# A change to a kernel

A Trainium2 kernel in raw Bass. Each change is traced through the code before it is run; then its result is given, and at the end why.

## The kernel

This version passes the check below. Parts that the changes do not touch are left out, as marked.

~~~python
from contextlib import ExitStack
import concourse.bass as bass
from concourse import mybir
F32 = mybir.dt.float32
I32 = mybir.dt.int32
ALU = mybir.AluOpType
ACT = mybir.ActivationFunctionType
X_AXIS = mybir.AxisListType.X
P = 128
EPS = 1e-5
GATE_EPS = 1e-4
EMPTY = 8192.0
def build(nc, t, out):
    B, S, D = t["x"].shape
    E, F, _ = t["L0_ffn_w1"].shape
    R = t["L1_ffn_wg_red"].shape[0]
    TOK = B * S
    TILES = TOK // P
    GT = 4
    G = TILES // GT
    W = GT * D
    FC = F // P
    ST = TILES + E - 1
    U = 6
    TURNS = -(-ST // U)
    WIN = 12
    RW = 2 * D + 4
# ... lines 28 to 31 left out
    tok_rows = [nc.dram_tensor("tok_rows0", [TOK, D], F32, kind="Internal").ap(),
                nc.dram_tensor("tok_rows1", [TOK, RW], F32, kind="Internal").ap()]
    mlp_rows = nc.dram_tensor("mlp_rows", [ST * P, D], F32, kind="Internal").ap()
    with ExitStack() as ctx:
        def sb(name, shape, dt=F32):
            return ctx.enter_context(nc.sbuf_tensor(name, shape, dt))
        def sem(name):
            return ctx.enter_context(nc.semaphore(name))
        X = sb("X", [P, TOK])
        ctxT = sb("ctxT", [P, TOK])
        WT = [[sb(f"WT{l}{m}", [P, D]) for m in "qkv"] for l in range(2)]
        bias_qk = sb("bias_qk", [P, 4])
        bias_v = sb("bias_v", [P, 2, D])
        W1 = [sb(f"W1_{l}", [P, E * F]) for l in range(2)]
        W2 = [sb(f"W2_{l}", [P, E * F]) for l in range(2)]
# ... lines 47 to 51 left out
        ident, ones = sb("ident", [P, P]), sb("ones", [P, P])
        before = sb("before", [P, P])
        iota_e = sb("iota_e", [P, E])
        iota_p = sb("iota_p", [P, P])
        iota_s = sb("iota_s", [P, ST])
        iota_w = sb("iota_w", [P, TURNS, WIN])
        token1 = sb("token1", [P, TILES])
# ... lines 59 to 64 left out
        ctx_raw = [sb(f"ctx_raw{i}", [P, GT, D]) for i in range(2)]
        xn = [sb(f"xn{i}", [P, GT, D]) for i in range(2)]
        xnT = [sb(f"xnT{i}", [P, W]) for i in range(2)]
        qT = [sb(f"qT{i}", [P, W]) for i in range(2)]
        kT = [sb(f"kT{i}", [P, W]) for i in range(2)]
# ... lines 70 to 73 left out
        xn2 = [sb(f"xn2{i}", [P, GT, D]) for i in range(2)]
# ... lines 75 to 86 left out
        rdg = [sb(f"rdg{i}", [P, GT]) for i in range(2)]
        ymlp = [sb(f"ymlp{i}", [P, W]) for i in range(2)]
        LG = sb("LG", [P, TILES, E])
        top = sb("top", [P, TILES])
        alpha = sb("alpha", [P, TILES])
        gl, gs = sb("gl", [P, GT, E]), sb("gs", [P, GT, E])
        gm, gd = sb("gm", [P, GT]), sb("gd", [P, GT])
        hit = sb("hit", [P, TILES, E])
        first = sb("first", [P, TILES])
        oh = sb("oh", [P, E, TILES])
        cum = sb("cum", [P, E, TILES])
        ones_et = sb("ones_et", [P, E * TILES])
        cnt, ends = sb("cnt", [P, E]), sb("ends", [P, E])
        tf, ti = sb("tf", [P, E]), sb("ti", [P, E], I32)
        tcnt, tend, off = sb("tcnt", [P, E]), sb("tend", [P, E]), sb("off", [P, E])
        slot_f = sb("slot_f", [P, TILES])
        slot = sb("slot", [P, TILES], I32)
        hi_i, lo_i = sb("hi_i", [P, TILES], I32), sb("lo_i", [P, TILES], I32)
        hi, lo = sb("hi", [P, TILES]), sb("lo", [P, TILES])
        in_lo = [sb(f"in_lo{i}", [P, P]) for i in range(4)]
        in_hi = [sb(f"in_hi{i}", [P, ST]) for i in range(4)]
        ge = sb("ge", [1, TURNS * WIN, E])
        eid_f, eid = sb("eid_f", [1, TURNS * WIN]), sb("eid", [1, TURNS * WIN], I32)
        inv_f, src_f, dst_f = sb("inv_f", [P, ST]), sb("src_f", [P, ST]), sb("dst_f", [P, ST])
        src, dst = sb("src", [P, ST], I32), sb("dst", [P, ST], I32)
        rows = [b[:, :, :].rearrange("p j d -> p (j d)") for b in (*v, *xn, *xn2)]
        rT = [sb(f"rT{i}", [P, P]) for i in range(3)]
        hb = [qT[0], qT[1], kT[0]]
        hT = [kT[1], xnT[0], xnT[1]]
        yb = [sb(f"yb{i}", [P, D]) for i in range(3)]
        ob = [sb(f"ob{i}", [P, D]) for i in range(3)]
        bank = [ctx.enter_context(nc.psum_tensor(f"bank{i}", [P, 512], F32)) for i in range(8)]
        pC, pS, pT, pK, pV, pP, pQ, pO = bank
        pL = pS[:, GT * S:GT * S + GT * E]
        pX, pH, pHT, pY = bank[0], bank[1:4], bank[4:7], bank[7]
        s_const = sem("s_const")
        s_wload = [sem(f"s_wload{i}") for i in range(5)]
        s_ident = sem("s_ident")
        s_bias = sem("s_bias")
        s_small = sem("s_small")
        s_l1w = sem("s_l1w")
        s_wt = sem("s_wt")
        s_wtc = sem("s_wtc")
        s_gate = sem("s_gate")
        s_tanh = sem("s_tanh")
        s_in = [sem(f"s_in{i}") for i in range(2)]
        s_cT, s_cTc = sem("s_cT"), sem("s_cTc")
        s_stA, s_pin, s_pow = sem("s_stA"), sem("s_pin"), sem("s_pow")
        s_xn, s_xT, s_xTc = sem("s_xn"), sem("s_xT"), sem("s_xTc")
        s_q, s_qc, s_k, s_kc, s_v, s_vc = (sem(n) for n in ("s_q", "s_qc", "s_k", "s_kc", "s_v", "s_vc"))
        s_sc, s_max, s_exp, s_rd, s_prn = (sem(n) for n in ("s_sc", "s_max", "s_exp", "s_rd", "s_prn"))
        s_nm, s_nmB, s_hat = sem("s_nm"), sem("s_nmB"), sem("s_hat")
        s_pT, s_pTc, s_pv, s_x1 = (sem(n) for n in ("s_pT", "s_pTc", "s_pv", "s_x1"))
        s_xn2, s_x2T, s_x2Tc, s_lg, s_lgc = (sem(n) for n in ("s_xn2", "s_x2T", "s_x2Tc", "s_lg", "s_lgc"))
        s_gsub, s_gexp, s_score = sem("s_gsub"), sem("s_gexp"), sem("s_score")
        s_store = [sem(f"s_store{i}") for i in range(2)]
        s_yback = [sem(f"s_yback{i}") for i in range(2)]
        s_x2 = sem("s_x2")
        s_dve = sem("s_dve")
        s_cnt, s_pfx, s_hilo, s_lo, s_invm, s_src, s_eid = (
            sem(n) for n in ("s_cnt", "s_pfx", "s_hilo", "s_lo", "s_invm", "s_src", "s_eid"))
        s_aexp, s_azs = sem("s_aexp"), sem("s_azs")
        s_row_in = [[sem(f"s_row_in{l}{i}") for i in range(6)] for l in range(2)]
        s_rt, s_rtc, s_h, s_hb, s_ht, s_hTc, s_y, s_yb = (
            sem(n) for n in ("s_rt", "s_rtc", "s_h", "s_hb", "s_ht", "s_hTc", "s_y", "s_yb"))
        s_out = [sem(f"s_out{i}") for i in range(3)]
        s_scat = [sem(f"s_scat{i}") for i in range(3)]
        s_y1 = sem("s_y1")
        N_CONST = 14
        POWS = G + 3
        block = ctx.enter_context(nc.Block())
        def n(l, g):
            return l * G + g + 1
        def cols(g):
            return slice(g * W, (g + 1) * W)
        def tiles3(ap):
            return ap.rearrange("p (j d) -> p j d", j=GT)
        def each_step(l, step):
            for i in range(-2, G + 3):
                step(i)
        def wait_group(eng, semaphore, l, g):
            if n(l, g) >= 1:
                eng.wait_ge(semaphore, n(l, g))
        def waits_stored(eng, l, z):
            stored = z // 2 * 16 if l == 0 else (G // 2 + z // 2 * 2) * 16
            if stored:
                eng.wait_ge(s_store[z % 2], stored)
        def each_tile(eng, lead, tail, step, with_experts=False):
            experts = load_experts(eng, 0) if with_experts else None
            for s in range(-lead, U):
                step(s // U, s % U, lambda k: experts[s + k + 1])
            with eng.Fori(1, ST // U) as q:
                experts_q = load_experts(eng, q) if with_experts else None
                for r in range(U):
                    step(q, r, lambda k: experts_q[r + k + 1])
            last = ST // U
            experts = load_experts(eng, last) if with_experts else None
            for s in range(last * U, ST + tail):
                step(s // U, s % U, lambda k: experts[s - last * U + k + 1])
        def ahead(q, r, k):
            return q + (r + k) // U, (r + k) % U
        def num(q, r):
            return U * q + r
        def load_experts(eng, q):
            return nc.values_load_multi_w_load_instructions(
                eid[0:1, bass.ds(q * WIN, WIN)], engines=[eng.engine], min_val=0, max_val=E - 1,
                skip_runtime_bounds_check_because="route() counts at most E - 1 ends, clamped by a min")[1]
        def third(q, r):
            return U // 3 * q + r // 3
        def valid(q, r):
            return not isinstance(q, int) or 0 <= num(q, r) < ST
        def has_before(l, q, r, k):
            return l == 1 or not isinstance(q, int) or num(q, r) >= k
        @block.sync
        def _(sp):
            def load_group(g):
                for dst_ap, rows_ap in ((tiles3(X[:, cols(g)]), x_rows), (ctx_raw[g % 2][:, :, :], ctx_rows)):
                    sp.dma_start(dst_ap, rows_ap[g * GT * P:(g + 1) * GT * P, :].rearrange("(j p) d -> p j d", p=P)
                                 ).then_inc(s_in[g % 2], 16)
# ... lines 206 to 219 left out
            def store_rows(l, g):
                sp.wait_ge(s_hat, n(l, g))
                to = tok_rows[l][g * GT * P:(g + 1) * GT * P, :].rearrange("(j p) d -> p j d", p=P)
                if l == 0:
                    sp.dma_start(to, hat[g % 2][:, :, 0:D]).then_inc(s_store[g % 2], 16)
                else:
                    sp.wait_ge(s_score, g + 1)
                    sp.dma_start(to[:, :, 0:D + 4], hat[g % 2][:, :, :]).then_inc(s_store[g % 2], 16)
                    sp.dma_start(to[:, :, D + 4:RW], tiles3(X[:, cols(g)])).then_inc(s_store[g % 2], 16)
            for g in range(2, G + 4):
                if g < G:
                    sp.wait_ge(s_cT, g - 1)
                    load_group(g)
                if g == 3:
                    sp.dma_start(W1[1][:, :].rearrange("p (e c d) -> p e c d", e=E, c=FC),
                                 t["L0_ffn_w1"].rearrange("e (c p) d -> p e c d", p=P)).then_inc(s_wload[1], 16)
                if g == 4:
                    sp.dma_start(W2[1][:, :].rearrange("p (e f) -> p e f", e=E),
                                 t["L0_ffn_w2"].rearrange("e p f -> p e f")).then_inc(s_wload[2], 16)
                if g == 5:
                    sp.dma_start(B1[:, :], t["L0_ffn_b1"].rearrange("e f -> (e f)").partition_broadcast(P)
                                 ).then_inc(s_wload[3], 16)
                    for l in range(2):
                        sp.dma_start(B2[l][:, :], t[f"L{l}_ffn_b2"].rearrange("e d -> (e d)").partition_broadcast(P)
                                     ).then_inc(s_wload[3], 16)
                if g >= 4:
                    store_rows(0, g - 4)
            sp.wait_ge(s_wt, 2 + 2 * E)
            sp.dma_start(W1[1][:, :].rearrange("p (e f) -> p e f", e=E),
                         t["L1_ffn_w1"].rearrange("e d f -> d e f")).then_inc(s_l1w, 16)
            sp.dma_start(W2[1][:, :].rearrange("p (e c d) -> p e c d", e=E, c=FC),
                         t["L1_ffn_w2"].rearrange("e (c p) d -> p e c d", p=P)).then_inc(s_l1w, 16)
            def store_mlp(q, r, _):
                q, r = ahead(q, r, -1)
                if not valid(q, r):
                    return
                sp.wait_ge(s_yb, num(q, r) + 1)
                sp.dma_start(mlp_rows[bass.ds((num(q, r)) * P, P), :], yb[r % 3][:, :]).then_inc(s_out[r % 3], 16)
            each_tile(sp, 0, 1, store_mlp)
            sp.wait_ge(s_hb, ST)
            sp.dma_start(B1[:, :], t["L1_ffn_b1"].rearrange("e f -> (e f)").partition_broadcast(P)
                         ).then_inc(s_wload[3], 16)
            for g in range(G):
                store_rows(1, g)
            for r in range(3):
                sp.wait_ge(s_scat[r], 16 * (ST // 3))
        @block.gpsimd
        def _(pool):
            pool.memset(ident[:, :], 0.0).then_inc(s_ident, 1)
            pool.memset(minus_half[:, :], -0.5).then_inc(s_const, 1)
            pool.wait_ge(s_ident, 1)
# ... lines 271 to 273 left out
            def rsqrt(l, i):
                pool.wait_ge(s_pin, l * POWS + i + 3)
                wait_group(pool, s_xn, l, min(i, G - 1))
                wait_group(pool, s_hat, l, i - 3)
                wait_group(pool, s_xn2, 0, i - 3 if l == 0 else G - 1)
                pool.tensor_tensor(pout[i % 2][:, :], pin[i % 2][:, :], minus_half[:, :], ALU.pow
                                   ).then_inc(s_pow, 1)
# ... lines 281 to 303 left out
            def norm_probs(l, g):
                pool.wait_ge(s_exp, n(l, g))
                pool.wait_ge(s_rd, n(l, g))
                if n(l, g) > 2:
                    pool.wait_ge(s_pT, n(l, g) - 2)
                pool.tensor_tensor(prn[g % 2][:, :, :], pr[g % 2][:, :, :],
                                   rdg[g % 2][:, :].unsqueeze(2).to_broadcast([P, GT, S]), ALU.mult
                                   ).then_inc(s_prn, 1)
            def mlp_norm(i):
                z = i - 2
                waits_stored(pool, 0, z)
                pool.wait_ge(s_pow, i + 2)
                for j in range(GT):
                    ins = pool.tensor_scalar(hat[z % 2][:, j, 0:D], X[:, z * W + j * D:z * W + (j + 1) * D],
                                             mvB[z % 2][:, j, 0:1], pout[(i - 1) % 2][:, 2 * GT + j:2 * GT + j + 1],
                                             ALU.subtract, ALU.mult)
                ins.then_inc(s_hat, 1)
            def gather_back(g):
                if g >= 2:
                    pool.wait_ge(s_stA, g - 1)
                for j in range(GT):
                    pool.indirect_dma_start(ymlp[g % 2][:, j * D:(j + 1) * D], None, mlp_rows,
                                            bass.IndirectOffsetOnAxis(ap=slot[:, g * GT + j:g * GT + j + 1], axis=0),
                                            bounds_check=ST * P - 1, oob_is_err=False
                                            ).then_inc(s_yback[g % 2], 16)
            def attention(l):
                def step(i):
                    if l == 0 and 0 <= i - 2 < G:
                        mlp_norm(i)
                    if 0 <= i < G:
                        norm_probs(l, i)
                    if i <= G and (l, i) != (0, -2):
                        rsqrt(l, i)
                    if l == 1 and i + 4 < G and i >= -2:
                        gather_back(i + 4)
                each_step(l, step)
            def gather(l, s):
                if s >= 6:
                    pool.wait_ge(s_rt if l == 0 else s_yb, l * ST + s - 5)
                pool.indirect_dma_start(rows[s % 6][:, 0:(D, RW)[l]], None, tok_rows[l],
                                        bass.IndirectOffsetOnAxis(ap=src[:, s:s + 1], axis=0),
                                        bounds_check=TOK - 1, oob_is_err=False).then_inc(s_row_in[l][s % 6], 16)
            def scatter(s):
                pool.wait_ge(s_yb, ST + s + 1)
                pool.indirect_dma_start(out_rows, bass.IndirectOffsetOnAxis(ap=dst[:, s:s + 1], axis=0),
                                        ob[s % 3][:, :], None,
                                        bounds_check=TOK - 1, oob_is_err=False).then_inc(s_scat[s % 3], 16)
            for l in range(2):
                attention(l)
                pool.wait_ge(s_src, l + 1)
                for h in range(2):
                    pool.wait_ge(s_store[h], 16 * (1 + 2 * l) * (G // 2))
                for s in range(ST + 6 * l):
                    if s < ST:
                        gather(l, s)
                    if l == 1 and s >= 6:
                        scatter(s - 6)
                if l == 0:
                    for r in range(3):
                        pool.wait_ge(s_out[r], 16 * (ST // 3))
                    gather_back(0)
                    gather_back(1)
        @block.scalar
        def _(act):
            act.dma_start(WT[0][0][:, :], t["L0_xattn_Wq"]).then_inc(s_wload[0], 16)
            act.dma_start(WT[0][1][:, :], t["L0_xattn_Wk"]).then_inc(s_wload[0], 16)
            act.dma_start(WT[0][2][:, :], t["L0_xattn_Wv"]).then_inc(s_wload[0], 16)
            for m in range(3):
                act.dma_start(WT[1][m][:, :], t[f"L1_xattn_W{'qkv'[m]}"]).then_inc(s_wload[0], 16)
            for l in range(2):
                act.wait_ge(s_wt, l + 1)
                for m in range(3):
                    ins = act.copy(WT[l][m][:, :], bank[6 + l][:, m * D:(m + 1) * D])
                ins.then_inc(s_wtc, 1)
            act.wait_ge(s_bias, 16 * 8)
            act.activation(tanh_g[:, :], graw[:, :], ACT.Tanh).then_inc(s_tanh, 1)
            def attention(l):
                def step(i):
                    a, b, c, z = i - 1, i + 1, i + 2, i - 2
                    if 0 <= a < G:
                        act.wait_ge(s_pT, n(l, a))
                        wait_group(act, s_pv, l, a - 2)
                        if n(l, a) <= 2:
                            act.wait_ge(s_const, N_CONST)
                        pP3 = pP[0:S, :].rearrange("p (j c) -> p j c", j=GT)
                        for h in range(2):
                            part = slice(h * S, (h + 1) * S)
                            ins = act.copy(prT[a % 2][part, :, part], pP3[:, :, part])
                        ins.then_inc(s_pTc, 1)
                    if 0 <= b < G:
                        act.wait_ge(s_nm, n(l, b))
                        wait_group(act, s_xT, l, b - 2)
                        for j in range(GT):
                            ins = act.activation(xn[b % 2][:, j, :], X[:, b * W + j * D:b * W + (j + 1) * D],
                                                 ACT.Identity, bias=nmA[i % 2][:, j:j + 1],
                                                 scale=pout[(i - 1) % 2][:, j:j + 1])
# ... lines 400 to 411 left out
                    if 0 <= b < G:
                        act.wait_ge(s_xT, n(l, b))
                        wait_group(act, s_q, l, b - 2)
                        act.copy(xnT[b % 2][:, :], pT[:, :]).then_inc(s_xTc, 1)
                    if 0 <= b < G:
                        act.wait_ge(s_k, n(l, b))
                        act.activation(kT[b % 2][:, :], pK[:, :], ACT.Identity,
                                       bias=bias_qk[:, 2 * l + 1:2 * l + 2]).then_inc(s_kc, 1)
                    if 0 <= z < G and l == 1:
                        act.wait_ge(s_nmB, z + 1)
# ... lines 422 to 427 left out
                        ins.then_inc(s_hat, 1)
                    if 0 <= z < G and l == 0:
                        act.wait_ge(s_x2T, n(l, z))
                        wait_group(act, s_lg, l, z - 2)
                        act.copy(xn2T[z % 2][:, :], pC[:, :]).then_inc(s_x2Tc, 1)
                    if 0 <= b < G:
                        act.wait_ge(s_q, n(l, b))
                        act.activation(qT[b % 2][:, :], pQ[:, :], ACT.Identity,
                                       bias=bias_qk[:, 2 * l:2 * l + 1]).then_inc(s_qc, 1)
                    if 0 <= z < G and l == 1:
                        act.wait_ge(s_x2T, n(l, z))
                        wait_group(act, s_lg, l, z - 2)
                        act.copy(xn2T[z % 2][:, :], pC[:, :]).then_inc(s_x2Tc, 1)
                    if 0 <= c < G and l == 0:
                        act.wait_ge(s_cT, c + 1)
                        act.copy(ctxT[:, cols(c)], pC[:, :]).then_inc(s_cTc, 1)
                each_step(l, step)
            def mlp(l):
                func = ACT.Relu if l == 0 else ACT.Gelu
                def step(q, r, expert):
                    q2, r2 = ahead(q, r, 2)
                    if l == 1 and valid(q2, r2):
                        act.wait_ge(s_rt, ST + num(q2, r2) + 1)
                        act.wait_ge(s_h, ST + num(q2, r2) - 2)
                        act.copy(rT[r2 % 3][:, :], pX[:, 0:P]).then_inc(s_rtc, 1)
                    if valid(q, r):
                        act.wait_ge(s_ht, l * ST + num(q, r) + 1)
                        if has_before(l, q, r, 3):
                            act.wait_ge(s_y, l * ST + num(q, r) - 2)
                        act.activation(hT[r % 3][:, :], pHT[r % 3][:, :], func).then_inc(s_hTc, 1)
                each_tile(act, 2, 0, step)
            attention(0)
            for k in range(2 * E):
                act.wait_ge(s_wt, 2 + k + 1)
                to = W1[0] if k < E else W2[0]
                act.copy(to[:, (k % E) * F:(k % E + 1) * F], bank[1 + k % 2][:, :]).then_inc(s_wtc, 1)
            act.wait_ge(s_azs, 1)
            act.activation(alpha[:, :], top[:, :], ACT.Exp, scale=-1.0).then_inc(s_aexp, 1)
            mlp(0)
            attention(1)
            mlp(1)
        @block.vector
        def _(dve):
            chain = [0]
            def link(ins):
                chain[0] += 1
                ins.then_inc(s_dve, 1)
                dve.wait_ge(s_dve, chain[0])
            def mark(ins):
                chain[0] += 1
                ins.then_inc(s_dve, 1)
                return chain[0]
            dve.memset(pin[0][:, :], 1.0)
            link(dve.memset(pin[1][:, :], 1.0))
            def gate_norms():
                dve.wait_ge(s_small, 16 * 5)
                link(dve.tensor_tensor(wg_sq[:, :], wg_raw[:, :], wg_raw[:, :], ALU.mult))
                link(dve.reduce_sum(wg_ss[:, :], wg_sq[:, :], X_AXIS))
                dve.tensor_scalar(wg_ss[:, :], wg_ss[:, :], GATE_EPS ** 2, None, ALU.max).then_inc(s_gate, 1)
            def gate_unit():
                dve.wait_ge(s_gate, 2)
                dve.tensor_scalar(wg_u[:, :], wg_raw[:, :], wg_r[:, :], None, ALU.mult).then_inc(s_gate, 1)
            def gate_weights():
                dve.wait_ge(s_gate, 4)
                dve.tensor_copy(gateT[0][:, :], bank[7][:, 0:E])
                dve.tensor_copy(ln_gT[:, :], bank[7][:, E:2 * E])
                dve.tensor_copy(ln_bT[:, :], bank[7][:, 2 * E:3 * E])
                dve.tensor_copy(wg_uT[:, :], bank[7][0:R, 3 * E:4 * E]).then_inc(s_gate, 1)
            def gate_product():
                dve.wait_ge(s_gate, 6)
                dve.tensor_copy(gateT[1][:, :], bank[7][:, 4 * E:5 * E]).then_inc(s_gate, 1)
            def bn(g):
                for j in range(GT):
                    ins = dve.bn_stats(bn6[:, j, :], X[:, g * W + j * D:g * W + (j + 1) * D])
                return mark(ins)
            def aggregate(g, mv):
                for j in range(GT):
                    ins = dve.bn_aggr(mv[g % 2][:, j, :], bn6[:, j, :])
                return mark(ins)
            def attention(l):
                scale = D ** -0.5 if l == 0 else 1.0
                def step(i):
# ... lines 510 to 526 left out
                    if 0 <= i + 1 < G:
                        b = i + 1
                        wait_group(dve, s_xn, l, b - 2)
                        dve.scalar_tensor_tensor(nmA[i % 2][:, :], mvA[b % 2][:, :, 0], -1.0, po[:, 0:GT],
                                                 ALU.mult, ALU.mult).then_inc(s_nm, 1)
                    if 0 <= z < G and l == 1:
                        wait_group(dve, s_hat, l, z - 2)
                        dve.scalar_tensor_tensor(nmB[i % 2][:, :], mvB[z % 2][:, :, 0], -1.0, po[:, GT:2 * GT],
                                                 ALU.mult, ALU.mult).then_inc(s_nmB, 1)
                    if 0 <= c < G and l == 0:
                        dve.wait_ge(s_dve, taken)
# ... lines 538 to 551 left out
                    if 0 <= i < G:
                        dve.wait_ge(s_dve, maxima)
                        dve.tensor_scalar(nmx[:, :], mx[:, :], -scale, None, ALU.mult).then_inc(s_max, 1)
                    if 0 <= c < G and l == 1:
                        dve.wait_ge(s_stA, c + 1)
                        taken = bn(c)
                    if l == 1 and 0 <= y:
                        dve.wait_ge(s_dve, gate_max)
                        dve.tensor_tensor(gl[:, :, :], lg, gm[:, :].unsqueeze(2).to_broadcast([P, GT, E]),
                                          ALU.subtract).then_inc(s_gsub, 1)
                    if 0 <= c < G:
                        dve.wait_ge(s_dve, taken)
# ... lines 564 to 575 left out
                    if 0 <= a < G:
                        dve.wait_ge(s_pv, n(l, a))
                        dve.tensor_tensor(X[:, cols(a)], X[:, cols(a)], pO[:, :], ALU.add).then_inc(s_x1, 1)
                        dve.wait_ge(s_x1, n(l, a))
                        taken = bn(a)
# ... lines 581 to 609 left out
                    if 0 <= z < G and l == 0:
                        dve.wait_ge(s_xn2, z + 1)
                        dve.wait_ge(s_hat, z + 1)
                        dve.scalar_tensor_tensor(tiles3(X[:, cols(z)]), xn2[z % 2][:, :, :], tanh_g[:, 2:3],
                                                 tiles3(X[:, cols(z)]), ALU.mult, ALU.add).then_inc(s_x2, 1)
                    if (l, i) == (0, -1):
                        gate_norms()
# ... lines 617 to 627 left out
            def route(l):
                dve.wait_ge(s_lgc, n(l, G - 1))
                ins = dve.reduce_max(top[:, :], LG[:, :, :], X_AXIS)
                if l == 0:
                    ins.then_inc(s_azs, 1)
                    dve.wait_ge(s_azs, 1)
                else:
                    link(ins)
                te = [P, TILES, E]
                link(dve.tensor_tensor(hit[:, :, :], LG[:, :, :], top[:, :].unsqueeze(2).to_broadcast(te), ALU.is_equal))
                link(dve.tensor_tensor(hit[:, :, :], hit[:, :, :], iota_e[:, :].unsqueeze(1).to_broadcast(te), ALU.mult))
                link(dve.tensor_reduce(first[:, :], hit[:, :, :], X_AXIS, ALU.min))
                link(dve.tensor_tensor(oh[:, :, :].rearrange("p e t -> p t e"), first[:, :].unsqueeze(2).to_broadcast(te),
                                       iota_e[:, :].unsqueeze(1).to_broadcast(te), ALU.is_equal))
                dve.reduce_sum(cnt[:, :], oh[:, :, :], X_AXIS).then_inc(s_cnt, 1)
                link(dve.tensor_tensor_scan(cum[:, :, :].rearrange("p e t -> p (e t)"), ones_et[:, :],
                                            oh[:, :, :].rearrange("p e t -> p (e t)"), 0.0, ALU.mult, ALU.add))
                dve.wait_ge(s_pfx, l + 1)
                link(dve.tensor_scalar(tf[:, :], bank[0][:, E:2 * E], float(P - 1), None, ALU.add))
                link(dve.tensor_copy(ti[:, :], tf[:, :]))
                link(dve.tensor_scalar(ti[:, :], ti[:, :], 7, None, ALU.logical_shift_right))
                link(dve.tensor_copy(tcnt[:, :], ti[:, :]))
                link(dve.tensor_tensor_scan(tend[:, :], ones_et[:, 0:E], tcnt[:, :], 0.0, ALU.mult, ALU.add))
                link(dve.tensor_tensor(ends[:, :], tend[:, :], tcnt[:, :], ALU.subtract))
                link(dve.tensor_scalar(ends[:, :], ends[:, :], float(P), -1.0, ALU.mult, ALU.add))
                link(dve.tensor_tensor(off[:, :], ends[:, :], bank[0][:, 0:E], ALU.add))
                link(dve.tensor_tensor(ends[:, :], cum[:, :, TILES - 1], cnt[:, :], ALU.subtract))
                link(dve.tensor_tensor(off[:, :], off[:, :], ends[:, :], ALU.subtract))
                et = [P, E, TILES]
                link(dve.tensor_tensor(cum[:, :, :], cum[:, :, :], off[:, :].unsqueeze(2).to_broadcast(et), ALU.add))
                link(dve.tensor_tensor(cum[:, :, :], cum[:, :, :], oh[:, :, :], ALU.mult))
                link(dve.reduce_sum(slot_f[:, :], cum[:, :, :].rearrange("p e t -> p t e"), X_AXIS))
                link(dve.tensor_copy(slot[:, :], slot_f[:, :]))
                dve.tensor_scalar(hi_i[:, :], slot[:, :], 7, None, ALU.logical_shift_right)
                link(dve.tensor_scalar(lo_i[:, :], slot[:, :], P - 1, None, ALU.bitwise_and))
                dve.tensor_copy(hi[:, :], hi_i[:, :])
                dve.tensor_copy(lo[:, :], lo_i[:, :]).then_inc(s_hilo, 1)
                dve.wait_ge(s_hilo, l + 1)
                for tt in range(TILES):
                    if l * TILES + tt >= 4:
                        dve.wait_ge(s_invm, l * TILES + tt - 3)
                    dve.tensor_scalar(in_lo[tt % 4][:, :], iota_p[:, :], lo[:, tt:tt + 1], None, ALU.is_equal)
                    dve.tensor_scalar(in_hi[tt % 4][:, :], iota_s[:, :], hi[:, tt:tt + 1], token1[:, tt:tt + 1],
                                      ALU.is_equal, ALU.mult).then_inc(s_lo, 1)
                we = [1, TURNS * WIN, E]
                link(dve.tensor_tensor(ge[:, :, :], iota_w[0:1, :, :].rearrange("p q k -> p (q k)").unsqueeze(2).to_broadcast(we),
                                       tend[0:1, :].unsqueeze(1).to_broadcast(we), ALU.is_ge))
                link(dve.reduce_sum(eid_f[:, :], ge[:, :, :], X_AXIS))
                link(dve.tensor_scalar(eid_f[:, :], eid_f[:, :], float(E - 1), None, ALU.min))
                dve.tensor_copy(eid[:, :], eid_f[:, :]).then_inc(s_eid, 1)
                dve.wait_ge(s_invm, (l + 1) * TILES)
                link(dve.tensor_copy(inv_f[:, :], bank[3][:, 0:ST]))
                link(dve.tensor_scalar(src_f[:, :], inv_f[:, :], -1.0, 0.0, ALU.add, ALU.max))
                if l == 1:
                    link(dve.tensor_scalar(dst_f[:, :], inv_f[:, :], 0.0, EMPTY, ALU.is_equal, ALU.mult))
                    link(dve.tensor_tensor(dst_f[:, :], dst_f[:, :], src_f[:, :], ALU.add))
                    link(dve.tensor_copy(dst[:, :], dst_f[:, :]))
                dve.tensor_copy(src[:, :], src_f[:, :]).then_inc(s_src, 1)
                if l == 0:
                    dve.wait_ge(s_aexp, 1)
                    link(dve.tensor_scalar(alpha[:, :], alpha[:, :], 1.0, None, ALU.add))
                    link(dve.reciprocal(alpha[:, :], alpha[:, :]))
                    link(dve.tensor_scalar(alpha[:, :], alpha[:, :], tanh_g[:, 2:3], None, ALU.mult))
            def mlp(l):
                base = l * ST
                dve.wait_ge(s_eid, l + 1)
                dve.wait_ge(s_wload[3], 48 + 16 * l)
                def step(q, r, expert):
                    q2, r2 = ahead(q, r, 2)
                    q1, r1 = ahead(q, r, 1)
                    q0, rp = ahead(q, r, -1)
                    if l == 0 and valid(q2, r2):
                        ev = expert(2)
                        dve.wait_ge(s_rt, num(q2, r2) + 1)
                        if has_before(0, q2, r2, 3):
                            dve.wait_ge(s_h, num(q2, r2) - 2)
                        dve.tensor_scalar(rT[r2 % 3][:, :], pX[:, 0:P], ln_gT[:, bass.ds(ev, 1)],
                                          ln_bT[:, bass.ds(ev, 1)], ALU.mult, ALU.add).then_inc(s_rtc, 1)
                    if valid(q1, r1):
                        ev = expert(1)
                        dve.wait_ge(s_h, base + num(q1, r1) + 1)
                        if has_before(l, q1, r1, 3):
                            dve.wait_ge(s_ht, base + num(q1, r1) - 2)
                        dve.tensor_tensor(hb[r1 % 3][:, :], pH[r1 % 3][:, :], B1[:, bass.ds(ev * F, F)], ALU.add
                                          ).then_inc(s_hb, 1)
                    if valid(q0, rp):
                        ev = expert(-1)
                        dve.wait_ge(s_y, base + num(q0, rp) + 1)
                        if l == 0:
                            if has_before(0, q0, rp, 3):
                                dve.wait_ge(s_out[rp % 3], 16 * third(q0, rp))
                            dve.tensor_tensor(yb[rp % 3][:, :], pY[:, 0:D], B2[l][:, bass.ds(ev * D, D)], ALU.add
                                              ).then_inc(s_yb, 1)
                        else:
                            if has_before(0, q0, rp, 3):
                                dve.wait_ge(s_scat[rp % 3], 16 * third(q0, rp))
                            link_y(dve.tensor_tensor(yb[rp % 3][:, :], pY[:, 0:D], B2[l][:, bass.ds(ev * D, D)], ALU.add),
                                   num(q0, rp) + 1)
                            dve.scalar_tensor_tensor(ob[rp % 3][:, :], yb[rp % 3][:, :], rows[rp][:, D:D + 1],
                                                     rows[rp][:, D + 4:RW], ALU.mult, ALU.add).then_inc(s_yb, 1)
                def link_y(ins, value):
                    ins.then_inc(s_y1, 1)
                    dve.wait_ge(s_y1, value)
                each_tile(dve, 2, 1, step, with_experts=True)
# ... lines 732 to 738 left out
        def _(pe):
            def tile_of(ap, j, w=D):
                return ap[:, j * w:(j + 1) * w]
            def transpose_ctx(g):
                pe.wait_ge(s_in[g % 2], 32 * (g // 2 + 1))
                if g >= 1:
                    pe.wait_ge(s_cTc, g)
                for j in range(GT):
                    ins = pe.transpose(tile_of(pC, j), ctx_raw[g % 2][:, j, :], ident[:, :])
                ins.then_inc(s_cT, 1)
            pe.wait_ge(s_ident, 2)
            pe.wait_ge(s_wload[0], 96)
            for l in range(2):
                for m in range(3):
                    ins = pe.transpose(bank[6 + l][:, m * D:(m + 1) * D], WT[l][m][:, :], ident[:, :])
                ins.then_inc(s_wt, 1)
            def gate_weights():
                pe.wait_ge(s_small, 16 * 5)
                pe.wait_ge(s_gate, 3)
                for m in range(3):
                    pe.transpose(bank[7][:, m * E:(m + 1) * E], raw_small[:, m, :], ident[0:E, 0:E])
                pe.transpose(bank[7][0:R, 3 * E:4 * E], wg_u[:, :], ident[0:E, 0:E]).then_inc(s_gate, 1)
            def gate_product():
                pe.wait_ge(s_gate, 5)
                pe.matmul(bank[7][:, 4 * E:5 * E], wg_red[:, :], wg_uT[:, :], start=True, stop=True).then_inc(s_gate, 1)
            def attention(l):
                wq, wk, wv = (w[:, :] for w in WT[l])
                def step(i):
                    a, b, c, y, z = i - 1, i + 1, i + 2, i - 3, i - 2
                    if 0 <= a < G:
                        pe.wait_ge(s_prn, n(l, a))
                        wait_group(pe, s_pTc, l, a - 1)
                        for j in range(GT):
                            ins = pe.transpose(pP[0:S, j * P:(j + 1) * P], prn[a % 2][:, j, :], ident[:, :])
                        ins.then_inc(s_pT, 1)
                    if 0 <= i < G:
                        pe.wait_ge(s_kc, n(l, i))
                        pe.wait_ge(s_qc, n(l, i))
                        wait_group(pe, s_exp, l, i - 1)
                        wait_group(pe, s_lgc, l, y - 1)
                        for j in range(GT):
                            for h in range(2):
                                at = j * P + h * S
                                ins = pe.matmul(pS[h * S:(h + 1) * S, j * S:(j + 1) * S], qT[i % 2][:, at:at + S],
                                                kT[i % 2][:, at:at + S], start=True, stop=True)
                        ins.then_inc(s_sc, 1)
                    if 0 <= y:
# ... lines 786 to 791 left out
                    if 0 <= b < G:
                        if l == 0:
                            pe.wait_ge(s_cTc, b + 1)
                        if n(l, b) == 1:
                            pe.wait_ge(s_wtc, 2)
                        wait_group(pe, s_kc, l, b - 1)
                        pe.matmul(pK[:, :], wk, ctxT[:, cols(b)], start=True, stop=True).then_inc(s_k, 1)
                    if (l, i) == (0, 1):
                        gate_product()
# ... lines 801 to 822 left out
                    if 0 <= i < G:
                        wait_group(pe, s_vc, l, i - 1)
                        for j in range(GT):
                            ins = pe.matmul(tile_of(pV, j), tile_of(ctxT[:, cols(i)], j), wv, start=True, stop=True)
                        ins.then_inc(s_v, 1)
                    if 0 <= b < G:
                        pe.wait_ge(s_xTc, n(l, b))
                        wait_group(pe, s_qc, l, b - 1)
                        pe.matmul(pQ[:, :], wq, xnT[b % 2][:, :], start=True, stop=True).then_inc(s_q, 1)
                    if 0 <= z < G and l == 1:
                        pe.wait_ge(s_hat, n(1, z))
                        wait_group(pe, s_x2Tc, 1, z - 1)
                        for j in range(GT):
                            ins = pe.transpose(tile_of(pC, j), hat[z % 2][:, j, 0:D], ident[:, :])
                        ins.then_inc(s_x2T, 1)
                    if 0 <= c < G and l == 0:
                        if z >= 0:
                            pe.wait_ge(s_x2Tc, z + 1)
                        transpose_ctx(c)
                    if (l, i) == (0, 0):
                        gate_weights()
                each_step(l, step)
            def route(l):
                pe.wait_ge(s_cnt, l + 1)
                pe.matmul(bank[0][:, 0:E], before[:, :], cnt[:, :], start=True, stop=True)
                pe.matmul(bank[0][:, E:2 * E], ones[:, :], cnt[:, :], start=True, stop=True).then_inc(s_pfx, 1)
                if l == 0:
                    pe.wait_ge(s_wload[1], 16)
                    pe.wait_ge(s_wload[2], 16)
                    for k in range(2 * E):
                        if k >= 2:
                            pe.wait_ge(s_wtc, 2 + k - 1)
                        raw = W1[1] if k < E else W2[1]
                        for c in range(FC):
                            col = (k % E) * F + c * P
                            ins = pe.transpose(bank[1 + k % 2][:, c * P:(c + 1) * P], raw[:, col:col + P], ident[:, :])
                        ins.then_inc(s_wt, 1)
                for tt in range(TILES):
                    pe.wait_ge(s_lo, l * TILES + tt + 1)
                    pe.matmul(bank[3][:, 0:ST], in_lo[tt % 4][:, :], in_hi[tt % 4][:, :],
                              start=(tt == 0), stop=(tt == TILES - 1)).then_inc(s_invm, 1)
                if l == 0:
                    pe.wait_ge(s_wtc, 2 + 2 * E)
                else:
                    pe.wait_ge(s_l1w, 32)
            def mlp(l):
                base = l * ST
                pe.wait_ge(s_eid, l + 1)
                pe.wait_ge(s_src, l + 1)
                def step(q, r, expert):
                    q2, r2 = ahead(q, r, 2)
                    q1, r1 = ahead(q, r, 1)
                    q0, rp = ahead(q, r, -1)
                    if valid(q2, r2):
                        pe.wait_ge(s_row_in[l][r2], 16 * (q2 + 1))
                        if has_before(l, q2, r2, 1):
                            pe.wait_ge(s_rtc, base + num(q2, r2))
                        pe.transpose(pX[:, 0:P], rows[r2][:, 0:D], ident[:, :]).then_inc(s_rt, 1)
                    if valid(q1, r1):
                        ev = expert(1)
                        pe.wait_ge(s_rtc, base + num(q1, r1) + 1)
                        if has_before(l, q1, r1, 3):
                            pe.wait_ge(s_hb, base + num(q1, r1) - 2)
                        pe.matmul(pH[r1 % 3][:, :], rT[r1 % 3][:, :], W1[l][:, bass.ds(ev * F, F)],
                                  start=True, stop=True).then_inc(s_h, 1)
                    if valid(q, r):
                        pe.wait_ge(s_hb, base + num(q, r) + 1)
                        if has_before(l, q, r, 3):
                            pe.wait_ge(s_hTc, base + num(q, r) - 2)
                        for c in range(FC):
                            ins = pe.transpose(pHT[r % 3][:, c * P:(c + 1) * P], hb[r % 3][:, c * P:(c + 1) * P], ident[:, :])
                        ins.then_inc(s_ht, 1)
                    if valid(q0, rp):
                        ev = expert(-1)
                        pe.wait_ge(s_hTc, base + num(q0, rp) + 1)
                        if has_before(l, q0, rp, 1):
                            pe.wait_ge(s_yb, base + num(q0, rp))
                        for c in range(FC):
                            ins = pe.matmul(pY[:, 0:D], hT[rp % 3][:, c * P:(c + 1) * P],
                                            W2[l][:, bass.ds(ev * F + c * P, P)],
                                            start=(c == 0), stop=(c == FC - 1))
                        ins.then_inc(s_y, 1)
                each_tile(pe, 2, 1, step, with_experts=True)
# ... lines 906 to 911 left out
_INS = ["x", "ctx_1024", "g_xattn", "g_ffn",
# ... lines 913 to 916 left out
def kernel(**inputs):
# ... lines 918 to 923 left out
    for name in _INS:
        a = _np.ascontiguousarray(inputs[name])
        arrays[f"in_{name}_dram"] = a
        args[name] = nc.dram_tensor(f"in_{name}_dram", a.shape, _mybir.dt.from_np(a.dtype), kind="ExternalInput").ap()
    out = nc.dram_tensor("out_0_dram", tuple(inputs["x"].shape), _mybir.dt.float32, kind="ExternalOutput").ap()
# ... lines 929 to 932 left out
~~~

## The check

Each version is built for the chip and then run in the instruction-level simulator with its race detector on. The run must end, and the outputs must be finite and agree with the reference within bounds. A version can fail by a data race, a semaphore race, a deadlock, NaN or inf, wrong values, a read of memory that it has not written, or a refusal by the build. The simulator fills memory that was never written with NaN and refuses most reads of bytes that still belong to an earlier tile. The race detector takes semaphore waits and drains, with what follows from them, as order. Queue order serves between TensorE's matmuls and transposes, except in the row-tile case below; on another engine it does not order a compute instruction's write after an earlier compute instruction's read, whatever the distance. It also counts as data races, when nothing orders them, two engines on one PSUM bank and 32-partition quadrant, reads included; two matmuls from different row tiles of one tiling mode into one bank and quadrant; and two Pool instructions in which different Q7 cores both read or both write the same 16 partitions, the cores being counted from each operand's start partition. A wait on an engine's compute instruction covers its earlier compute instructions. Most reads of SBUF or PSUM bytes last written under another tensor's name are refused, padding included.

## Change 1, to the kernel above

~~~diff
--- before.py
+++ after.py
@@ -103,8 +103,10 @@
         slot = sb("slot", [P, TILES], I32)
         hi_i, lo_i = sb("hi_i", [P, TILES], I32), sb("lo_i", [P, TILES], I32)
         hi, lo = sb("hi", [P, TILES]), sb("lo", [P, TILES])
-        in_lo = [sb(f"in_lo{i}", [P, P]) for i in range(4)]
-        in_hi = [sb(f"in_hi{i}", [P, ST]) for i in range(4)]
+        in_lo = [*[b[:, :, :] for b in (*xn, *xn2)], *[b[:, :].rearrange("p (j d) -> p j d", j=GT) for b in (*qT, *kT)]]
+        HT = 8
+        in_hi = [b[:, 0:HT * ST].rearrange("p (j s) -> p j s", j=HT) for b in
+                 (*[c[:, :, :].rearrange("p j d -> p (j d)") for c in ctx_raw], *[y[:, :] for y in ymlp])]
         ge = sb("ge", [1, TURNS * WIN, E])
         eid_f, eid = sb("eid_f", [1, TURNS * WIN]), sb("eid", [1, TURNS * WIN], I32)
         inv_f, src_f, dst_f = sb("inv_f", [P, ST]), sb("src_f", [P, ST]), sb("dst_f", [P, ST])
@@ -143,6 +145,7 @@
         s_yback = [sem(f"s_yback{i}") for i in range(2)]
         s_x2 = sem("s_x2")
         s_dve = sem("s_dve")
+        s_eqhi, s_inhi = sem("s_eqhi"), sem("s_inhi")
         s_cnt, s_pfx, s_hilo, s_lo, s_invm, s_src, s_eid = (
             sem(n) for n in ("s_cnt", "s_pfx", "s_hilo", "s_lo", "s_invm", "s_src", "s_eid"))
         s_aexp, s_azs = sem("s_aexp"), sem("s_azs")
@@ -337,6 +340,11 @@
                     if l == 1 and i + 4 < G and i >= -2:
                         gather_back(i + 4)
                 each_step(l, step)
+            def route(l):
+                for k in range(TILES // HT):
+                    pool.wait_ge(s_eqhi, l * TILES // HT + k + 1)
+                    pool.tensor_tensor(in_hi[k], in_hi[k], token1[:, k * HT:(k + 1) * HT].unsqueeze(2
+                                       ).to_broadcast([P, HT, ST]), ALU.mult).then_inc(s_inhi, 1)
             def gather(l, s):
                 if s >= 6:
                     pool.wait_ge(s_rt if l == 0 else s_yb, l * ST + s - 5)
@@ -350,6 +358,7 @@
                                         bounds_check=TOK - 1, oob_is_err=False).then_inc(s_scat[s % 3], 16)
             for l in range(2):
                 attention(l)
+                route(l)
                 pool.wait_ge(s_src, l + 1)
                 for h in range(2):
                     pool.wait_ge(s_store[h], 16 * (1 + 2 * l) * (G // 2))
@@ -377,6 +386,11 @@
                 ins.then_inc(s_wtc, 1)
             act.wait_ge(s_bias, 16 * 8)
             act.activation(tanh_g[:, :], graw[:, :], ACT.Tanh).then_inc(s_tanh, 1)
+            def copy_weights(part):
+                for k in range(part * E // 2, (part + 1) * E // 2):
+                    act.wait_ge(s_wt, 2 + k + 1)
+                    to = W1[0] if k < E else W2[0]
+                    act.copy(to[:, (k % E) * F:(k % E + 1) * F], (pK, pQ)[k % 2][:, :]).then_inc(s_wtc, 1)
             def attention(l):
                 def step(i):
                     a, b, c, z = i - 1, i + 1, i + 2, i - 2
@@ -441,6 +455,8 @@
                     if 0 <= c < G and l == 0:
                         act.wait_ge(s_cT, c + 1)
                         act.copy(ctxT[:, cols(c)], pC[:, :]).then_inc(s_cTc, 1)
+                    if l == 0 and i >= G - 1:
+                        copy_weights(i - (G - 1))
                 each_step(l, step)
             def mlp(l):
                 func = ACT.Relu if l == 0 else ACT.Gelu
@@ -457,10 +473,6 @@
                         act.activation(hT[r % 3][:, :], pHT[r % 3][:, :], func).then_inc(s_hTc, 1)
                 each_tile(act, 2, 0, step)
             attention(0)
-            for k in range(2 * E):
-                act.wait_ge(s_wt, 2 + k + 1)
-                to = W1[0] if k < E else W2[0]
-                act.copy(to[:, (k % E) * F:(k % E + 1) * F], bank[1 + k % 2][:, :]).then_inc(s_wtc, 1)
             act.wait_ge(s_azs, 1)
             act.activation(alpha[:, :], top[:, :], ACT.Exp, scale=-1.0).then_inc(s_aexp, 1)
             mlp(0)
@@ -642,16 +654,16 @@
                 dve.reduce_sum(cnt[:, :], oh[:, :, :], X_AXIS).then_inc(s_cnt, 1)
                 link(dve.tensor_tensor_scan(cum[:, :, :].rearrange("p e t -> p (e t)"), ones_et[:, :],
                                             oh[:, :, :].rearrange("p e t -> p (e t)"), 0.0, ALU.mult, ALU.add))
+                link(dve.tensor_tensor(ends[:, :], cum[:, :, TILES - 1], cnt[:, :], ALU.subtract))
+                link(dve.tensor_scalar(ends[:, :], ends[:, :], 1.0, None, ALU.add))
                 dve.wait_ge(s_pfx, l + 1)
                 link(dve.tensor_scalar(tf[:, :], bank[0][:, E:2 * E], float(P - 1), None, ALU.add))
                 link(dve.tensor_copy(ti[:, :], tf[:, :]))
                 link(dve.tensor_scalar(ti[:, :], ti[:, :], 7, None, ALU.logical_shift_right))
                 link(dve.tensor_copy(tcnt[:, :], ti[:, :]))
                 link(dve.tensor_tensor_scan(tend[:, :], ones_et[:, 0:E], tcnt[:, :], 0.0, ALU.mult, ALU.add))
-                link(dve.tensor_tensor(ends[:, :], tend[:, :], tcnt[:, :], ALU.subtract))
-                link(dve.tensor_scalar(ends[:, :], ends[:, :], float(P), -1.0, ALU.mult, ALU.add))
-                link(dve.tensor_tensor(off[:, :], ends[:, :], bank[0][:, 0:E], ALU.add))
-                link(dve.tensor_tensor(ends[:, :], cum[:, :, TILES - 1], cnt[:, :], ALU.subtract))
+                link(dve.tensor_tensor(off[:, :], tend[:, :], tcnt[:, :], ALU.subtract))
+                link(dve.scalar_tensor_tensor(off[:, :], off[:, :], float(P), bank[0][:, 0:E], ALU.mult, ALU.add))
                 link(dve.tensor_tensor(off[:, :], off[:, :], ends[:, :], ALU.subtract))
                 et = [P, E, TILES]
                 link(dve.tensor_tensor(cum[:, :, :], cum[:, :, :], off[:, :].unsqueeze(2).to_broadcast(et), ALU.add))
@@ -663,12 +675,16 @@
                 dve.tensor_copy(hi[:, :], hi_i[:, :])
                 dve.tensor_copy(lo[:, :], lo_i[:, :]).then_inc(s_hilo, 1)
                 dve.wait_ge(s_hilo, l + 1)
-                for tt in range(TILES):
-                    if l * TILES + tt >= 4:
-                        dve.wait_ge(s_invm, l * TILES + tt - 3)
-                    dve.tensor_scalar(in_lo[tt % 4][:, :], iota_p[:, :], lo[:, tt:tt + 1], None, ALU.is_equal)
-                    dve.tensor_scalar(in_hi[tt % 4][:, :], iota_s[:, :], hi[:, tt:tt + 1], token1[:, tt:tt + 1],
-                                      ALU.is_equal, ALU.mult).then_inc(s_lo, 1)
+                for g in range(G):
+                    if g % 2 == 0:
+                        wide = [P, HT, ST]
+                        dve.tensor_tensor(in_hi[g // 2], iota_s[:, :].unsqueeze(1).to_broadcast(wide),
+                                          hi[:, g * GT:g * GT + HT].unsqueeze(2).to_broadcast(wide), ALU.is_equal
+                                          ).then_inc(s_eqhi, 1)
+                    cols4 = slice(g * GT, (g + 1) * GT)
+                    dve.tensor_tensor(in_lo[g], iota_p[:, :].unsqueeze(1).to_broadcast([P, GT, P]),
+                                      lo[:, cols4].unsqueeze(2).to_broadcast([P, GT, P]), ALU.is_equal
+                                      ).then_inc(s_lo, 1)
                 we = [1, TURNS * WIN, E]
                 link(dve.tensor_tensor(ge[:, :, :], iota_w[0:1, :, :].rearrange("p q k -> p (q k)").unsqueeze(2).to_broadcast(we),
                                        tend[0:1, :].unsqueeze(1).to_broadcast(we), ALU.is_ge))
@@ -676,7 +692,7 @@
                 link(dve.tensor_scalar(eid_f[:, :], eid_f[:, :], float(E - 1), None, ALU.min))
                 dve.tensor_copy(eid[:, :], eid_f[:, :]).then_inc(s_eid, 1)
                 dve.wait_ge(s_invm, (l + 1) * TILES)
-                link(dve.tensor_copy(inv_f[:, :], bank[3][:, 0:ST]))
+                link(dve.tensor_copy(inv_f[:, :], pV[:, 0:ST]))
                 link(dve.tensor_scalar(src_f[:, :], inv_f[:, :], -1.0, 0.0, ALU.add, ALU.max))
                 if l == 1:
                     link(dve.tensor_scalar(dst_f[:, :], inv_f[:, :], 0.0, EMPTY, ALU.is_equal, ALU.mult))
@@ -761,6 +777,20 @@
             def gate_product():
                 pe.wait_ge(s_gate, 5)
                 pe.matmul(bank[7][:, 4 * E:5 * E], wg_red[:, :], wg_uT[:, :], start=True, stop=True).then_inc(s_gate, 1)
+            def transpose_weights(part):
+                if part == 0:
+                    pe.wait_ge(s_wload[1], 16)
+                    pe.wait_ge(s_wload[2], 16)
+                    pe.wait_ge(s_kc, G)
+                    pe.wait_ge(s_qc, G)
+                for k in range(part * E // 2, (part + 1) * E // 2):
+                    if k >= 2:
+                        pe.wait_ge(s_wtc, 2 + k - 1)
+                    raw = W1[1] if k < E else W2[1]
+                    for c in range(FC):
+                        col = (k % E) * F + c * P
+                        ins = pe.transpose((pK, pQ)[k % 2][:, c * P:(c + 1) * P], raw[:, col:col + P], ident[:, :])
+                    ins.then_inc(s_wt, 1)
             def attention(l):
                 wq, wk, wv = (w[:, :] for w in WT[l])
                 def step(i):
@@ -839,6 +869,8 @@
                         if z >= 0:
                             pe.wait_ge(s_x2Tc, z + 1)
                         transpose_ctx(c)
+                    if l == 0 and i >= G - 1:
+                        transpose_weights(i - (G - 1))
                     if (l, i) == (0, 0):
                         gate_weights()
                 each_step(l, step)
@@ -846,20 +878,12 @@
                 pe.wait_ge(s_cnt, l + 1)
                 pe.matmul(bank[0][:, 0:E], before[:, :], cnt[:, :], start=True, stop=True)
                 pe.matmul(bank[0][:, E:2 * E], ones[:, :], cnt[:, :], start=True, stop=True).then_inc(s_pfx, 1)
-                if l == 0:
-                    pe.wait_ge(s_wload[1], 16)
-                    pe.wait_ge(s_wload[2], 16)
-                    for k in range(2 * E):
-                        if k >= 2:
-                            pe.wait_ge(s_wtc, 2 + k - 1)
-                        raw = W1[1] if k < E else W2[1]
-                        for c in range(FC):
-                            col = (k % E) * F + c * P
-                            ins = pe.transpose(bank[1 + k % 2][:, c * P:(c + 1) * P], raw[:, col:col + P], ident[:, :])
-                        ins.then_inc(s_wt, 1)
                 for tt in range(TILES):
-                    pe.wait_ge(s_lo, l * TILES + tt + 1)
-                    pe.matmul(bank[3][:, 0:ST], in_lo[tt % 4][:, :], in_hi[tt % 4][:, :],
+                    if tt % GT == 0:
+                        pe.wait_ge(s_lo, l * G + tt // GT + 1)
+                    if tt % HT == 0:
+                        pe.wait_ge(s_inhi, l * TILES // HT + tt // HT + 1)
+                    pe.matmul(pV[:, 0:ST], in_lo[tt // GT][:, tt % GT, :], in_hi[tt // HT][:, tt % HT, :],
                               start=(tt == 0), stop=(tt == TILES - 1)).then_inc(s_invm, 1)
                 if l == 0:
                     pe.wait_ge(s_wtc, 2 + 2 * E)
~~~

### Trace

1. Hunks in order.
 - `in_lo` becomes eight [P,GT,P] views of `xn`, `xn2`, `qT`, `kT`. `in_hi` becomes four [P,HT,ST] views of `ctx_raw` and `ymlp`, HT=8.
 - Semaphores `s_eqhi` and `s_inhi` are added.
 - Pool gains `route(l)`, an in-place multiply of `in_hi[k]` by `token1`.
 - Act's weight copies move into the last four l=0 steps and read `pK`, `pQ` (banks 3 and 6).
 - DVE's offset arithmetic is reordered. The one-hots are built by group, and `inv_f` is read from `pV` (bank 4).
 - PE's weight transposes move into the same four steps. The route matmuls target `pV` and wait on `s_lo` per group and `s_inhi` per eight tiles.

2. Shapes. Are there enough views? `in_lo[g]` needs G=8, so TILES=32. The shape line is unprinted, but eight views and four `in_hi` views both match 32 tiles. `16 * (ST // 3)` as a full count needs ST divisible by 3; E=8 would give ST=39, which is. Then HT*ST=312, within W=512. `l * TILES // HT` is 0 and 4, and DVE increments `s_eqhi` at g=0,2,4,6, four per layer. For tt=0, 17, 31 the indices are `in_lo` 0/4/7 and `in_hi` 0/2/3, with inner tile 0, 1, 3 and 0, 1, 7. The PE waits in l=1 are `s_lo` 9, 13, 16 and `s_inhi` 5, 7, 8. They match the increments.

3. Offset arithmetic. Old: `(tend-tcnt)*P - 1 + prefix - (cum_last - cnt)`. New: `ends = cum_last - cnt + 1`, then `(tend-tcnt)*P + prefix - ends`. Same value. `cnt` carries no link, yet the linked scan after it is waited on, which covers the earlier reduction. `bank[0]` is read only after `s_pfx`, and the fused op has one PSUM input, as the Trainium skill's PSUM page demands of VectorE.

4. Weight transposes: are `pK` and `pQ` free at step G-1? Their last matmuls have b=G-1, issued in step G-2. Part 0 waits `s_kc >= G` and `s_qc >= G`, so Act has read both banks. For k=2 PE waits `s_wtc >= 3`, which is copy 0, before refilling `pK`; k=15 waits `s_wtc >= 16`, copy 13. Parts give k 0-3, 4-7, 8-11, 12-15, and i runs G-1 to G+2, so all 2E are covered on both engines. `s_wload[1]` and `[2]` rise from loads issued at sp g=3 and g=4, before any store wait in those trips.

5. Does the interleaving deadlock? PE at the end of step G-1 needs copies 0 and 1, which Act reaches at the end of its step G-1. Act's printed waits there are `s_pT` for G-2, `s_x2T` for G-3 and hidden softmax work; the printed counterpart on PE, `s_pT`, lies in PE's step G-1 ahead of the transposes. At step G, k=4 needs copy 2, still in Act's part 0, whose input PE issued before. At G+2, k=12 needs copy 10 from Act's step G+1. Lines of both steps are left out; no printed wait on Act looks to a later PE step. No cycle follows from what is printed.

6. `W1[0]` and `W2[0]` are now written earlier. Their printed readers are in `mlp(0)`, behind `pe.wait_ge(s_wtc, 2 + 2 * E)`, which the diff keeps. The l=1 load over `W1[1]` still waits `s_wt >= 2 + 2E`, the last transpose.

7. Is `pV` free for the inversion? Its V matmul comes at i=G-1. Route's matmuls wait `s_lo`, hence DVE's route, hence `s_lgc` for the last group, far past the V evacuation that attention's products needed. The reader of `s_v` is left out, but the PV result feeds X and thus the logits. Afterwards `pHT[0]` is the same bank: PE enters `mlp` only after `s_src`, behind DVE's linked `inv_f` copy. `pH[2]` and `pHT[2]` reuse banks 3 and 6 after the final `s_wtc`. No bank is shared at once.

8. `in_lo` views in l=0. PE reads `xn`, `qT`, `kT` before the last logits matmul, and DVE waits `s_lgc`, which is downstream of a wait on that matmul; a wait on a PE matmul covers PE's earlier matmuls and transposes. `xn2` is also read by DVE itself in the `s_x2` update. Does queue order have to protect DVE's later write? No: route's `link` waits follow that update and cover it. The DVE page warns that queue order gives no same-engine visibility, and these waits do not lean on it.

9. After route, who overwrites those bytes? Gathers into `rows` (`xn`, `xn2`) wait `s_src`, after `s_invm >= (l+1)*TILES`. `hb` (`qT`, `kT[0]`) is written by DVE after the same wait. `hT[0]` is `kT[1]`, written by Act after `s_ht`, a PE transpose behind all route matmuls. In l=1 the previous users are the `mlp(0)` reads and attention(1), again upstream of `s_lgc`. The removed `s_invm` ring wait is not missed, since eight views replace a ring of four and layers are separated.

10. `in_hi` views. `ctx_raw` is last read by PE in `transpose_ctx`, before `s_lgc`. `ymlp` in l=0 has no printed use before route; `gather_back(0)` follows `s_out` in full, downstream of PE's matmuls. In l=1 does a reader of `ymlp` linger? `gather_back` frees a buffer on `s_stA`, and DVE waits `s_stA >= c + 1` for every c up to G-1, before route. The line performing the read is left out; that semaphore stands for it.

11. Pool's multiply. It waits `s_eqhi` for the k-th equality, writes in place, and PE waits `s_inhi`. All operands are fp32 SBUF from partition 0, so each Q7 core keeps its own 16 partitions, as the GPSIMD page states, and no PSUM is touched. `token1` is a setup constant; its writer is left out, but Act waits `s_const >= N_CONST` in attention(0), and Pool's later waits descend from it through the probabilities and X. DVE's next write of `in_hi` in l=1 follows `s_invm` of l=0, hence Pool's write. Pool's route needs nothing from PE, so PE's wait on `s_inhi` cannot loop back.

12. Names: every view keeps its tensor's name, and its read columns are written under that name first. The new semaphores have one producer each, rising in order.

13. Weighing. No fault is met in the printed lines. The riskiest access is DVE writing `in_hi[2]`, `in_hi[3]` over `ymlp` in l=1, closed by `dve.wait_ge(s_stA, c + 1)`; next is the PE/Act interleaving of the weights, closed by the matching parts and `s_wtc` counts. The forecast is a pass, with the left-out attention lines as residual risk.

Verdict before the run: it passes the check (chance of passing: 84 in 100).

### Result

The version passed the check.

## Why change 1 passed

A near version failed with a data race:

~~~text
PsumBankConflict: PSUM bank conflict (core 0): PE WRITE(bank3) and the earlier Activation READ(bank3) both use PSUM bank 3, partitions 0-31, and nothing orders them: the earlier instruction is Activation instruction #148 and engine PE is only synchronized with Activation instructions through #147.
Prior Instruction I-1318 : ACT TensorCopy wait:S[s_wt]>=17 out=[dt.float32@W2_0_set+3072:[[4096, 128], [1, 512]]] in=[dt.float32@bank3_set:[[512, 128], [1, 512]]]  update:S[s_wtc]++1
[cut]
~~~

From that version to this one:

~~~diff
--- before.py
+++ after.py
@@ -693,5 +693,5 @@
                 dve.tensor_copy(eid[:, :], eid_f[:, :]).then_inc(s_eid, 1)
                 dve.wait_ge(s_invm, (l + 1) * TILES)
-                link(dve.tensor_copy(inv_f[:, :], bank[3][:, 0:ST]))
+                link(dve.tensor_copy(inv_f[:, :], pV[:, 0:ST]))
                 link(dve.tensor_scalar(src_f[:, :], inv_f[:, :], -1.0, 0.0, ALU.add, ALU.max))
                 if l == 1:
@@ -884,5 +884,5 @@
                     if tt % HT == 0:
                         pe.wait_ge(s_inhi, l * TILES // HT + tt // HT + 1)
-                    pe.matmul(bank[3][:, 0:ST], in_lo[tt // GT][:, tt % GT, :], in_hi[tt // HT][:, tt % HT, :],
+                    pe.matmul(pV[:, 0:ST], in_lo[tt // GT][:, tt % GT, :], in_hi[tt // HT][:, tt % HT, :],
                               start=(tt == 0), stop=(tt == TILES - 1)).then_inc(s_invm, 1)
                 if l == 0:
~~~

The easiest place to break was the bank that takes the inversion after the weight copies moved into the last attention steps. Those transposes fill `(pK, pQ)[k % 2]`, which is banks 3 and 6. PE holds a refill back with `pe.wait_ge(s_wtc, 2 + k - 1)`. For the last, k=15, that is 16, which covers copies 0 to 13. Copies 14 and 15 are confirmed only by `pe.wait_ge(s_wtc, 2 + 2 * E)`, after the inversion matmuls.

The near version ran those matmuls into `bank[3]`, which is `pK`. Its message names the Act copy that waits `s_wt` >=17 and writes `W2_0` at 3072. That is k=14 (2+14+1; (14-8)*512), an unconfirmed read of bank 3. PE's write is likely the first inversion matmul. Two engines on one bank and quadrant with no order is the checker's rule, and the Trainium skill's PSUM page reports collision errors on hardware.

The passing version writes `pV[:, 0:ST]`, bank 4, which no weight copy reads. Its earlier V values were evacuated before the last logits, and `dve.wait_ge(s_lgc, n(l, G - 1))` precedes the one-hots that PE waits for. The exact reader of `pV` is left out. The kernel before the change could use bank 3 because its weight copies read `bank[1 + k % 2]`, banks 1 and 2.

The trace in hindsight. Steps 4 and 7 decided it. Step 4 counted "k=15 waits `s_wtc >= 16`, copy 13", and step 7 put the inversion in `pV` and banks 3 and 6 after the final `s_wtc`. Neither step said that copies 14 and 15 are still open while the matmuls run, which is what the bank change guards.

Step 5 is false in "Act's printed waits there are `s_pT` for G-2, `s_x2T` for G-3": at i=G-1 the printed waits also include `s_pv` for G-4 and `s_lg` for G-5. Both name earlier groups, so its conclusion stands. Step 11 overstates in "Pool's route needs nothing from PE": `s_eqhi` comes from DVE after `dve.wait_ge(s_pfx, l + 1)`, which PE's prefix matmuls raise. PE issues those before its first wait on `s_inhi`, so there is still no loop.

Steps 5, 7, 10 and 11 rested partly on left-out lines: the hidden softmax waits, the reader of `pV`, the reader of `ymlp` and the writer of `token1`. The pass settles those doubts for the checker.

To carry over. When weight transposes and copies move ahead of later matmuls, count which copies the last reuse wait confirms; the final ones stay open, so the next matmuls need another bank or 32-partition quadrant, or a wait before them.
